# A change to a kernel

A Trainium2 kernel in Tile. Each change is traced through the code before it is run; then its result is given, and at the end why.

## The reference

~~~python
import numpy as np
import jax
import jax.numpy as jnp
def _softmax(x, axis=-1):
    return jax.nn.softmax(x, axis=axis)
def _gelu(x):
    return jax.nn.gelu(x, approximate=True)
def _silu(x):
    return jax.nn.silu(x)
def _sigmoid(x):
    return jax.nn.sigmoid(x)
def _layernorm(x, axis=-1, eps=1e-5):
    m = jnp.mean(x, axis=axis, keepdims=True)
    v = jnp.var(x, axis=axis, keepdims=True)
    return (x - m) / jnp.sqrt(v + eps)
def _scatter_add(tgt, idx, src, axis=0):
    return tgt.at[idx].add(src)
def _segment_sum(src, seg, n):
    return jax.ops.segment_sum(src, seg, n)
kernel_name = 'mk_adj_preln_d2_adj_512_aa432c'
def setup_inputs(seed: int = 0):
    np.random.seed(seed)
    _w = jnp.asarray
    def _rec_inputs():
        import jax
        import jax.numpy as jnp
        _gk = jax.random.key(seed)
        x = -0.0003929 + 0.9999 * jax.random.normal(jax.random.fold_in(_gk, 1), (32, 512, 512), jnp.float32)
        _w = (1.0 + jnp.arange(512, dtype=jnp.float32)) ** -0.5
        _w = _w / _w.mean()
        _pij = jnp.clip(0.03125 * _w[:, None] * _w[None, :], 0.0, 1.0)
        _a = jax.random.uniform(jax.random.fold_in(_gk, 2), (32, 512, 512)) < _pij
        _a = jnp.logical_or(_a, jnp.eye(512, dtype=bool))
        _af = _a.astype(jnp.float32)
        _af = _af * jax.random.uniform(jax.random.fold_in(_gk, 3), (32, 512, 512), jnp.float32, 0.05, 1)
        adj = _af
        _nm = jnp.ones((32, 512), dtype=bool)
        nodemask = jnp.where(_nm, 1.0, 0.0).astype(jnp.float32)
        return x, adj, nodemask
    x, adj, nodemask = _rec_inputs()
    def _L0_gnn_setup():
        import jax, jax.numpy as jnp
        import numpy as np
        EPS = 1e-06
        key = jax.random.key(seed)
        k1, k2, k3 = jax.random.split(key, 3)
        B, N, F, O = (8, 4096, 512, 512)
        x = jax.random.normal(k1, (B, N, F), dtype=jnp.float32)
        adj = jax.random.uniform(k2, (B, N, N), dtype=jnp.float32)
        W = jax.random.normal(k3, (O, 2 * F), dtype=jnp.float32) * (1.0 / np.sqrt(2 * F))
        return {'x': x, 'adj': adj, 'W': W}
    _L0_gnn_all = _L0_gnn_setup()
    _L0_gnn_in = {k: v for k, v in _L0_gnn_all.items() if k in ('W', )}
    del _L0_gnn_all
    def _L1_gnn_setup():
        import jax, jax.numpy as jnp
        import numpy as np
        B, N, IN_DIM, ATT_DIM = (2, 8192, 512, 512)
        key = jax.random.key(seed)
        k1, k2, k3, k4 = jax.random.split(key, 4)
        X = jax.random.normal(k1, (B, N, IN_DIM), dtype=jnp.float32)
        adj = jax.random.uniform(k2, (B, N, N), dtype=jnp.float32)
        mask = jnp.ones((B, N), dtype=jnp.float32)
        Wqk = jax.random.normal(k3, (IN_DIM, 2 * ATT_DIM), dtype=jnp.float32) / np.sqrt(IN_DIM)
        Wv = jax.random.normal(k4, (IN_DIM, IN_DIM), dtype=jnp.float32) / np.sqrt(IN_DIM)
        return {'X': X, 'adj': adj, 'mask': mask, 'Wqk': Wqk, 'Wv': Wv}
    _L1_gnn_all = _L1_gnn_setup()
    _L1_gnn_in = {k: v for k, v in _L1_gnn_all.items() if k in ('Wqk', 'Wv', )}
    del _L1_gnn_all
    return {
        "x": x,
        "adj": adj,
        "nodemask": nodemask,
        "L0_gnn_W": _L0_gnn_in["W"],
        "L1_gnn_Wqk": _L1_gnn_in["Wqk"],
        "L1_gnn_Wv": _L1_gnn_in["Wv"],
    }
def reference(x, adj, nodemask, L0_gnn_W, L1_gnn_Wqk, L1_gnn_Wv):
    import jax
    import jax.numpy as jnp
    def _L0_gnn_ref(x, adj, W):
        import jax, jax.numpy as jnp
        import numpy as np
        EPS = 1e-06
        deg = jnp.sum(adj, axis=-1, keepdims=True)
        agg = jnp.einsum('bij,bjf->bif', adj, x) / jnp.maximum(deg, EPS)
        cat = jnp.concatenate([x, agg], axis=2)
        out = jnp.einsum('bnf,of->bno', cat, W)
        return jax.nn.relu(out)
    def _L1_gnn_ref(X, adj, mask, Wqk, Wv):
        import jax, jax.numpy as jnp
        import numpy as np
        B, N, IN_DIM, ATT_DIM = (2, 8192, 512, 512)
        qk = X @ Wqk
        q, k = jnp.split(qk, 2, axis=-1)
        v = X @ Wv
        att_dim = q.shape[-1]
        inv_scale = 1.0 / jnp.sqrt(jnp.float32(att_dim))
        k_m = k * mask[:, :, None]
        agg = jnp.einsum('bij,bjd->bid', adj, k_m)
        w = inv_scale * mask * jnp.einsum('bid,bid->bi', q, agg)
        L = jax.nn.softmax(w, axis=1)[:, :, None] * v
        return L
    h = jnp.maximum(_layernorm(x, axis=-1), 0.0)
    x = x + _L0_gnn_ref(h, adj, L0_gnn_W)
    h = jnp.maximum(_layernorm(x, axis=-1), 0.0)
    x = x + _L1_gnn_ref(h, adj, nodemask, L1_gnn_Wqk, L1_gnn_Wv)
    return x
~~~

## The kernel

This version passes the check below. Parts that the changes do not touch are left out, as marked.

~~~python
import math
from contextlib import ExitStack
import concourse.bass as bass
import concourse.tile as tile
from concourse import mybir
from concourse.bass import ts
from concourse.masks import make_identity
from concourse._compat import with_exitstack
from concourse.bass_isa import ReduceOp
F32 = mybir.dt.float32
AF = mybir.ActivationFunctionType
ALU = mybir.AluOpType
AX = mybir.AxisListType
P = 128
DEG_EPS = 1e-6
LN_EPS = 1e-5
@with_exitstack
def kernel_body(
    ctx: ExitStack,
    tc: tile.TileContext,
    x: bass.AP,
    adj: bass.AP,
    nodemask: bass.AP,
    w0: bass.AP,
    wqk: bass.AP,
    wv: bass.AP,
    out: bass.AP,
):
    nc = tc.nc
    B, N, F = x.shape
    C = N // P
    H = F // 2
    Q = 4
    R = 32
    assert N == F == 512 and w0.shape[0] == F and wv.shape[1] == F and B > 3
    scale = 1.0 / math.sqrt(wqk.shape[1] // 2)
    const = ctx.enter_context(tc.tile_pool(name="const", bufs=1))
    big = ctx.enter_context(tc.tile_pool(name="big", bufs=1))
    small = ctx.enter_context(tc.tile_pool(name="small", bufs=2))
    dram = ctx.enter_context(tc.tile_pool(name="dram", bufs=2, space=bass.MemoryType.DRAM))
    ps_m = ctx.enter_context(tc.tile_pool(name="ps_m", bufs=8, space=bass.MemoryType.PSUM))
    LEFT = {1: 0, 2: 1, 3: 2, 4: 3, 5: 4, 6: 5, 7: 6}
    RIGHT = {1: 0, 2: 2, 3: 3, 4: 1, 5: 4, 6: 5, 7: 6}
    LEFT_IN = {1: 0, 2: 2, 3: 1, 4: 3, 5: 4, 6: 5, 7: 6}
    PLACE = {2: 0, 3: 1, 4: 2, 7: 3, 1: 4, 6: 5, 5: 6}
    AT = {p: j for j, p in PLACE.items()}
    ORDER = [1, 2, 6, 5, 7, 3, 4]
    def slots(tag, bufs, name, pool=None):
        return (pool or big).tile([P, 7, 2, H], F32, tag=tag, bufs=bufs, name=name)
    def block(name):
        return big.tile([P, 2, H], F32, tag="tmp", bufs=4, name=name)
    def mm_tile(name):
        return ps_m.tile([P, 2, H], F32, tag="m", name=name)
    def add(o, a, b, on=None):
        (on or nc.vector).tensor_tensor(o, a, b, op=ALU.add)
    def sub(o, a, b, on=None):
        (on or nc.vector).tensor_tensor(o, a, b, op=ALU.subtract)
    def copy(o, i):
        nc.scalar.activation(o, i, AF.Copy)
    def left_sums(s, on=None):
        return [
            lambda: add(s(4), s(2), s(3), on), lambda: sub(s(6), s(0), s(2), on),
            lambda: sub(s(5), s(4), s(0), on), lambda: sub(s(2), s(1), s(5), on),
        ]
    def right_sums(s, on=None):
        return [
            lambda: sub(s(4), s(1), s(0), on), lambda: sub(s(6), s(3), s(1), on),
            lambda: sub(s(5), s(3), s(4), on), lambda: sub(s(1), s(2), s(5), on),
        ]
    def of(t):
        return lambda i: t[:, i]
    def product(name, terms, place, finish):
        def m(k, p, first):
            n = 0
            for lt, rt in terms:
                right = rt(k)
                for rc in range(2):
                    for dk in range(2):
                        nc.tensor.matmul(
                            p[:, rc, :],
                            lt[:, LEFT[k], dk, ts(rc, P)],
                            right[:, dk, :],
                            start=first and n == 0,
                            stop=True,
                            skip_group_check=True,
                        )
                        n += 1
                yield
        pp = mm_tile(f"pp_{name}")
        yield from m(1, pp, True)
        c11 = place(0, 0)
        copy(c11, pp)
        pr = mm_tile(f"pr_{name}")
        yield from m(2, pr, True)
        finish(0, 0, c11, pr, c11)
        yield from m(6, pp, False)
        c12 = place(0, 1)
        copy(c12, pp)
        pq = mm_tile(f"pq_{name}")
        yield from m(5, pq, True)
        m5 = block(f"m5_{name}")
        copy(m5, pq)
        yield from m(7, pp, False)
        c22 = place(1, 1)
        copy(c22, pp)
        finish(1, 1, c22, m5, c22)
        yield from m(3, pq, False)
        finish(0, 1, c12, pq, c12)
        yield from m(4, pp, False)
        finish(1, 0, None, pp, None)
    def right(t):
        return lambda k: t[:, RIGHT[k]]
    def run(phase, n, plan):
        for i in range(n):
            if phase is not None:
                next(phase)
            for f in plan.get(i, []):
                f()
        if phase is not None:
            assert next(phase, "end") == "end"
    class Later:
        def __init__(self, tiles, c):
            self.tiles, self.c = tiles, c
        def __getitem__(self, k):
            return self.tiles[self.c][k]
    class Plan(dict):
        def at(self, n, f, *args):
            self.setdefault(n, []).append(lambda: f(*args))
    def by_rows(src):
        t = src.rearrange("(q c r) f -> q r c f", q=Q, c=C)
        return [t[q] for q in range(Q)]
    def load_rows(t, src):
        for q, rows in enumerate(by_rows(src)):
            nc.sync.dma_start(out=t[q * R:(q + 1) * R, :, :], in_=rows)
    def half_tile(name):
        return big.tile([P, 2, 512], F32, tag="n", bufs=2, name=name)
    def half_rows(t, src, h):
        for q, rows in enumerate(by_rows(src)):
            nc.sync.dma_start(out=t[q * R:(q + 1) * R, :, :], in_=rows[:, 2 * h:2 * h + 2, :])
    def exchange(src, name, t=None):
        if t is None:
            t = big.tile([P, 8, P], F32, tag="s", bufs=2, name=name)
        for q in range(Q):
            nc.sync.dma_start(out=t[q * R:(q + 1) * R, :, :], in_=src[:, :, ts(q, P)].rearrange("k r j -> r k j"))
        return t
    mhalf = const.tile([P, C], F32, name="mhalf")
    nc.vector.memset(mhalf, -0.5)
    X, AT_, DEG, W, Y, H1M, H1T, U, TV = ({} for _ in range(9))
    def xu_tile(name):
        return big.tile([P, C * 512], F32, tag="xu", bufs=2, name=name)
    def room_x(b):
        t = xu_tile(f"xu_{b}")
        X[b] = t.rearrange("p (c f) -> p c f", c=C)
        U[b] = t.rearrange("p (k i f) -> p k i f", k=4, i=2)
    def load_x(b):
        room_x(b)
        load_rows(X[b], x[b])
    def norm_tiles(name):
        k = name[0]
        mv = small.tile([P, C, 2], F32, tag=f"mv{k}", name=f"mv{name}")
        rstd = small.tile([P, C], F32, tag=f"rstd{k}", name=f"rstd{name}")
        nmr = small.tile([P, C], F32, tag=f"nmr{k}", name=f"nmr{name}")
        return mv, rstd, nmr
    def statistics(src, t, c, name):
        st = small.tile([P, 6], F32, tag="st", bufs=4, name=f"st{name}_{c}")
        nc.vector.bn_stats(st, src)
        nc.vector.bn_aggr(t[0][:, c, :], st)
    def variance(t, a=0, b=C):
        mv, rstd, nmr = t
        nc.vector.tensor_scalar(rstd[:, a:b], mv[:, a:b, 1], LN_EPS, None, op0=ALU.add)
        nc.gpsimd.tensor_tensor(rstd[:, a:b], rstd[:, a:b], mhalf[:, a:b], op=ALU.pow)
    def shift(t, a=0, b=C):
        mv, rstd, nmr = t
        nc.vector.scalar_tensor_tensor(
            nmr[:, a:b], mv[:, a:b, 0], -1.0, rstd[:, a:b], op0=ALU.mult, op1=ALU.mult
        )
    def normalize(o, i, t, c):
        nc.scalar.activation(o, i, AF.Relu, scale=t[1][:, c:c + 1], bias=t[2][:, c:c + 1])
    def scratch(tag, name):
        return dram.tile([C, P, 512], F32, tag=tag, name=name)
    def halves(d):
        return d.rearrange("(h c) (q r) j -> h (c q) r j", h=2, q=Q)
    class Turned:
        def __init__(self, tag, b):
            self.d = scratch(f"d{tag}", f"d{tag}_{b}")
            self.tag, self.b = tag, b
            self.s = {}
        def read(self, h):
            self.s[h] = exchange(halves(self.d)[h], f"s{self.tag}_{self.b}_{h}")
        def turn(self, h, dst):
            o = dst[:, 2 * h:2 * h + 2, :, :].rearrange("p a b (k r) -> p k (a b) r", r=R)
            nc.vector.transpose(o, self.s.pop(h).rearrange("p k (c r) -> p k c r", r=R))
        def turn_slot(self, h, a, slot):
            o = slot.rearrange("p (b k r) -> p k b r", b=2, r=R)
            nc.vector.transpose(o, self.s[h][:, :, ts(a, 2 * R)].rearrange("p k (c r) -> p k c r", r=R))
    class FrontH:
        def __init__(self, b):
            self.b = b
            self.to = Turned("hT", b)
            self.t = norm_tiles(f"0_{b}")
            self.n = {}
        def load(self, h, t=None):
            self.n[h] = half_tile(f"n_{self.b}_{h}") if t is None else t
            half_rows(self.n[h], x[self.b], h)
        def stats(self, c):
            statistics(self.n[c // 2][:, c % 2, :], self.t, c, f"0_{self.b}")
        def write(self, c):
            v = self.n[c // 2][:, c % 2, :]
            normalize(v, v, self.t, c)
            nc.sync.dma_start(out=self.to.d[c], in_=v)
        def turn(self, h):
            self.to.turn(h, hT)
        def sums(self, i):
            left_sums(of(hT))[i]()
    class FrontA:
        def __init__(self, b):
            self.b = b
            self.to = Turned("aT", b)
            DEG[b] = small.tile([P, C], F32, tag="deg", bufs=4, name=f"deg_{b}")
            self.rdeg = small.tile([P, C], F32, tag="rdeg", name=f"rdeg_{b}")
            self.n = {}
        def load(self, h):
            self.n[h] = half_tile(f"a_{self.b}_{h}")
            half_rows(self.n[h], adj[self.b], h)
        def sum(self, c):
            v = self.n[c // 2][:, c % 2, :]
            nc.scalar.activation(v, v, AF.Copy, accum_out=DEG[self.b][:, c:c + 1])
        def degrees(self, h):
            v = DEG[self.b][:, 2 * h:2 * h + 2]
            nc.vector.tensor_scalar(v, v, DEG_EPS, None, op0=ALU.max)
            nc.vector.reciprocal(self.rdeg[:, 2 * h:2 * h + 2], v)
        def factor(self):
            W[self.b] = small.tile([P, C], F32, tag="wd", bufs=3, name=f"wd_{self.b}")
            nc.gpsimd.tensor_tensor(W[self.b], DEG[self.b], mraw[:, :, self.b], op=ALU.mult)
        def write(self, c):
            v = self.n[c // 2][:, c % 2, :]
            nc.scalar.activation(v, v, AF.Copy, scale=self.rdeg[:, c:c + 1])
            nc.sync.dma_start(out=self.to.d[c], in_=v)
        def turn(self, h):
            if h == 0:
                AT_[self.b] = slots("aT", 1, f"aT_{self.b}")
            self.to.turn(h, AT_[self.b])
        def sums(self, i):
            left_sums(of(AT_[self.b]))[i]()
    class FrontH1:
        def __init__(self, b):
            self.b = b
            self.to = Turned("h1T", b)
            self.t = norm_tiles(f"1_{b}")
            self.x1 = dram.tile([P, 2048], F32, tag="dx1", name=f"dx1_{b}")
        def stats(self, c):
            statistics(X[self.b][:, c, :], self.t, c, f"1_{self.b}")
        def keep(self):
            nc.sync.dma_start(out=self.x1, in_=X[self.b].rearrange("p c f -> p (c f)"))
        def rows(self, c):
            return H1M[self.b][:, 2 * (c // 2):2 * (c // 2) + 2, c % 2, :]
        def write(self, c):
            if c == 0:
                H1M[self.b] = slots("yh", 1, f"h1m_{self.b}")
            normalize(self.rows(c), X[self.b][:, c, :].rearrange("p (a f) -> p a f", a=2), self.t, c)
            nc.sync.dma_start(out=self.to.d[c].rearrange("p (a f) -> p a f", a=2), in_=self.rows(c))
        def mask(self, c):
            nc.scalar.activation(self.rows(c), self.rows(c), AF.Copy, scale=mraw[:, c, self.b:self.b + 1])
        def masked_sums(self, i):
            right_sums(of(H1M[self.b]))[i]()
        def turn(self, h):
            if h == 0:
                H1T[self.b] = big.tile([P, 7, 7, P], F32, tag="h1T", bufs=1, name=f"h1T_{self.b}")
            for a in range(2):
                self.to.turn_slot(h, a, H1T[self.b][:, 2 * h + a, 0:4, :].rearrange("p i f -> p (i f)"))
        def sums(self, i):
            left_sums(lambda s: H1T[self.b][:, s, 0:4, :])[i]()
        def inner_sums(self, i, a, b, s4=None):
            swap = {0: 0, 1: 2, 2: 1, 3: 3, 4: 4, 5: 5, 6: 6}
            s = lambda n: H1T[self.b][:, a:b, swap[n], :]
            if i == 3 and s4 is not None:
                sub(s4[:, a:b, :], s(1), s(5))
            else:
                left_sums(s)[i]()
    class Stream:
        def __init__(self):
            self.d = dram.tile([7, P, 2, H], F32, tag="dw1", bufs=1, name="dw1")
            self.tiles = []
            self.n = 0
        def load(self):
            k = ORDER[self.n % 7]
            t = big.tile([P, 2, H], F32, tag="w1", bufs=4, name=f"w1_{self.n}")
            nc.sync.dma_start(out=t, in_=self.d[RIGHT[k]])
            self.tiles.append((k, t))
            self.n += 1
        def take(self, k):
            want, t = self.tiles.pop(0)
            assert want == k
            return t
    def into(t):
        def finish(r, c, o, p, s):
            if s is None:
                copy(t[:, 2 * r + c, :, :], p)
            else:
                add(o, p, s)
        return (lambda r, c: t[:, 2 * r + c, :, :]), finish
    def layer0_y(b):
        y = Y[b] = slots("yh", 1, f"y_{b}")
        return product(f"y_{b}", [(hT, right(w2R))], *into(y))
    def layer0_out(b, w1):
        def place(r, c):
            return block(f"o_{b}_{r}{c}")
        def finish(r, c, o, p, s):
            dst = X[b][:, 2 * r:2 * r + 2, ts(c, H)]
            if s is not None:
                add(o, p, s)
                p = o
            nc.vector.scalar_tensor_tensor(dst, p, 0.0, dst, op0=ALU.max, op1=ALU.add)
        return product(f"o_{b}", [(hT, w1), (AT_[b], right(Y[b]))], place, finish)
    def layer1_u(b):
        return product(f"u_{b}", [(AT_[b], right(H1M[b]))], *into(U[b]))
    def layer1_tv(b):
        t = TV[b] = tv
        left = H1T[b]
        def m(k, banks, first):
            for half in ((2, 1), (3, 0)):
                for n in half:
                    if first:
                        banks[n] = mm_tile(f"ptv_{b}_{k}_{n}")
                    for i, p in enumerate(range(2 * n, min(2 * n + 2, 7))):
                        j = AT[p]
                        nc.tensor.matmul(
                            banks[n][:, :, ts(i, P)],
                            left[:, LEFT[k], LEFT_IN[j], :],
                            mvR[:, RIGHT[k], RIGHT[j], :, :],
                            start=first and i == 0,
                            stop=True,
                            skip_group_check=True,
                        )
                yield half
        def part(o, n):
            first = [0, 4, 8, 10][n] + (2 if n < 2 else 3) * (o % 2)
            return t[:, o // 2, :, first:first + min(2, 7 - 2 * n), :].rearrange("p w b f -> p w (b f)")
        def parts(k, banks, first, use):
            for half in m(k, banks, first):
                yield
                for n in half:
                    use(n, banks[n][:, :, 0:P * min(2, 7 - 2 * n)])
        def keep(o):
            return lambda n, p: copy(part(o, n), p)
        def plus(o):
            return lambda n, p: add(part(o, n), p, part(o, n))
        pp, pr, pq, m5 = {}, {}, {}, {}
        def keep5(n, p):
            m5[n] = block(f"m5_tv_{b}_{n}")[:, :, 0:P * min(2, 7 - 2 * n)]
            copy(m5[n], p)
        yield from parts(1, pp, True, keep(0))
        yield from parts(2, pr, True, plus(0))
        yield from parts(6, pp, False, keep(1))
        yield from parts(5, pq, True, keep5)
        yield from parts(7, pp, False, lambda n, p: add(part(3, n), p, m5[n]))
        yield from parts(3, pq, False, plus(1))
        yield from parts(4, pp, False, keep(2))
    def layer1_one(b, which, held=None):
        t = TV[b] = tv
        left = H1T[b]
        def m(k, banks, first):
            for n in range(2):
                if first:
                    banks[n] = mm_tile(f"pw_{which}_{b}_{k}_{n}").rearrange("p a f -> p (a f)")
                for i, p in enumerate(range(4 * n, min(4 * n + 4, 7))):
                    j = AT[p]
                    s = LEFT[k]
                    nc.tensor.matmul(
                        banks[n][:, ts(i, P)],
                        held[:, s, :] if held is not None and j == 3 else left[:, s, LEFT_IN[j], :],
                        mvR[:, RIGHT[k], RIGHT[j], which, :],
                        start=first and i == 0,
                        stop=True,
                        skip_group_check=True,
                    )
                yield n
        def part(o, n):
            rows = t[:, o // 2, which]
            if n == 0:
                return rows[:, 0:8, :].rearrange("p (n c i) f -> p n c i f", n=2, c=2)[:, :, o % 2]
            return rows[:, 8 + 3 * (o % 2):11 + 3 * (o % 2), :]
        def like(n, p):
            if n == 0:
                return p.rearrange("p (n i f) -> p n i f", n=2, i=2)
            return p[:, 0:3 * P].rearrange("p (i f) -> p i f", f=P)
        def parts(k, banks, first, use):
            for n in m(k, banks, first):
                yield
                use(n, like(n, banks[n]))
        def keep(o):
            return lambda n, p: copy(part(o, n), p)
        def plus(o):
            return lambda n, p: add(part(o, n), p, part(o, n))
        pp, pr, pq, m5 = {}, {}, {}, {}
        def keep5(n, p):
            m5[n] = like(n, block(f"m5_w_{which}_{b}_{n}").rearrange("p a f -> p (a f)"))
            copy(m5[n], p)
        yield from parts(1, pp, True, keep(0))
        yield from parts(2, pr, True, plus(0))
        yield from parts(6, pp, False, keep(1))
        yield from parts(5, pq, True, keep5)
        yield from parts(7, pp, False, lambda n, p: add(part(3, n), p, m5[n]))
        yield from parts(3, pq, False, plus(1))
        yield from parts(4, pp, False, keep(2))
    def layer1_v(b, blocks):
        def finish(r, c, o, p, s):
            if s is not None:
                add(o, p, s)
                p = o
            blocks[r, c] = p
        lt = H1T[b][:, :, 0:4, :].rearrange("p s (d r) f -> p s d (r f)", d=2)
        def rt(k):
            return mvR[:, RIGHT[k], 0:4, 1, :].rearrange("p (d e) f -> p d e f", d=2)
        return product(f"v_{b}", [(lt, rt)], lambda r, c: block(f"v_{b}_{r}{c}"), finish)
    class Post:
        def __init__(self, b, f1):
            self.b, self.f1 = b, f1
            self.acc = small.tile([P, C], F32, tag="acc", name=f"acc_{b}")
            self.w = small.tile([P, C], F32, tag="w", name=f"w_{b}")
            self.e = small.tile([P, C], F32, tag="e", name=f"e_{b}")
            self.sm = small.tile([P, C], F32, tag="sm", name=f"sm_{b}")
            for n in ("top", "gtop", "ntop", "es", "gs", "rs"):
                setattr(self, n, small.tile([P, 1], F32, tag=n, name=f"{n}_{b}"))
            self.n = {}
        def recombine(self, i, rows, which, on=None):
            def s(j):
                p = PLACE[j]
                first, step = (4 + p, 3) if p >= 4 else (4 * (p // 2) + p % 2, 2)
                t = TV[self.b][:, :, which, first:first + step + 1:step, :]
                return t if rows is None else t[:, rows]
            o, x1, x2 = [(2, 1, 2), (1, 1, 6), (5, 1, 5), (3, 5, 3), (6, 1, 7), (7, 5, 7), (4, 6, 4)][i]
            add(s(o), s(x1), s(x2), on)
        def row(self, c, which):
            return TV[self.b][:, c // 2, which, 4 * (c % 2):4 * (c % 2) + 4, :].rearrange("p i f -> p (i f)")
        def dot(self, c):
            v = self.row(c, 0).rearrange("p (a f) -> p a f", a=2)
            u = U[self.b][:, 2 * (c // 2):2 * (c // 2) + 2, c % 2, :]
            nc.vector.scalar_tensor_tensor(
                v, v, 1.0, u, op0=ALU.mult, op1=ALU.mult, accum_out=self.acc[:, c:c + 1]
            )
        def scores(self):
            nc.vector.tensor_tensor(self.w, self.acc, W[self.b], op=ALU.mult)
            nc.vector.tensor_reduce(self.top, self.w, AX.X, ALU.max)
        def maximum(self):
            nc.gpsimd.partition_all_reduce(self.gtop, self.top, channels=P, reduce_op=ReduceOp.max)
        def shift(self):
            nc.vector.tensor_scalar(self.ntop, self.gtop, -1.0, None, op0=ALU.mult)
        def exponents(self):
            nc.scalar.activation(self.e, self.w, AF.Exp, bias=self.ntop)
        def row_sum(self):
            nc.vector.tensor_reduce(self.es, self.e, AX.X, ALU.add)
            nc.gpsimd.partition_all_reduce(self.gs, self.es, channels=P, reduce_op=ReduceOp.add)
        def weights(self):
            nc.vector.reciprocal(self.rs, self.gs)
            nc.vector.tensor_scalar(self.sm, self.e, self.rs, None, op0=ALU.mult)
        def apply(self, c):
            v = self.row(c, 1)
            nc.scalar.activation(v, v, AF.Copy, scale=self.sm[:, c:c + 1])
        def half(self, h):
            return TV[self.b][:, h, 1, 0:8, :].rearrange("p i f -> p (i f)")
        def add_x1(self, h):
            nc.gpsimd.dma_start(out=self.half(h), in_=self.f1.x1[:, ts(h, 1024)], accum_op=ALU.add)
        def load_x1(self):
            self.o = xu_tile(f"out_{self.b}").rearrange("p (c f) -> p c f", c=C)
            nc.sync.dma_start(out=self.o.rearrange("p c f -> p (c f)"), in_=self.f1.x1)
        def finish(self, r, c):
            v = self.blocks[r, c]
            for a in range(2):
                o = self.o[:, 2 * r + a, ts(c, H)]
                nc.vector.scalar_tensor_tensor(
                    o, v[:, a, :], self.sm[:, 2 * r + a:2 * r + a + 1], o, op0=ALU.mult, op1=ALU.add
                )
        def store_block(self, r, c):
            for q, dst in enumerate(by_rows(out[self.b])):
                (nc.scalar if q % 2 else nc.sync).dma_start(
                    out=dst[:, 2 * r:2 * r + 2, ts(c, H)], in_=self.o[q * R:(q + 1) * R, 2 * r:2 * r + 2, ts(c, H)]
                )
        def store(self, h):
            v = self.half(h).rearrange("p (c f) -> p c f", c=2)
            for q, dst in enumerate(by_rows(out[self.b])):
                nc.sync.dma_start(out=dst[:, 2 * h:2 * h + 2, :], in_=v[q * R:(q + 1) * R])
    wide = const.tile([P, 14, 2, H], F32, name="wide")
    w2R, hT = wide[:, 0:7], wide[:, 7:14]
    tv = const.tile([P, 2, 2, 14, P], F32, name="tv")
    def weight_source(src):
        return src.rearrange("(k r) j -> k r j", r=R)
    def turn_right(t, h, k, dst):
        nc.vector.transpose(
            dst[:, 2 * k + h, :, :].rearrange("p b (k r) -> p k b r", r=R),
            t[:, :, ts(k, 2 * R)].rearrange("p k (c r) -> p k c r", r=R),
        )
    def turn_rows(t, h, dst, ordered):
        t = t.rearrange("p k (a r) -> p k a r", r=R)
        if ordered:
            for q in range(2):
                o = dst.rearrange("p a (c q r) -> p q c a r", c=C, q=Q)[:, 2 * h + q]
                nc.vector.transpose(o, t[:, q * 4:(q + 1) * 4, :, :])
        else:
            nc.vector.transpose(dst[:, :, ts(h, H)].rearrange("p a (k r) -> p k a r", r=R), t)
    mraw = const.tile([P, C, B], F32, name="mraw")
    def in_order(t):
        return t.rearrange("p (c q r) -> p q c r", c=C, q=Q)
    def natural(t):
        return t.rearrange("p (q c r) -> p q c r", c=C, q=Q)
    held = {}
    def turn_chunk(src, c, name):
        p = held[name, c] = mm_tile(f"{name}_{c}").rearrange("p a f -> p (a f)")
        for k in range(C):
            nc.tensor.transpose(p[:, ts(k, P)], src[:, ts(k, P)], held["identity"])
    def keep_chunk(dst, c, name, by=copy):
        by(
            dst[:, 2 * (c // 2):2 * (c // 2) + 2, :, ts(c % 2, P)],
            held.pop((name, c)).rearrange("p (a b i) -> p a b i", a=2, b=2),
        )
    FH, FA, F1 = {}, {}, {}
    stream = Stream()
    mv_shape = [P, 7, 7, 2, P]
    def mv_tile(name):
        return big.tile(mv_shape, F32, tag="mv", bufs=1, name=name)
    def chain(p, f, n):
        p.at(n(2), f.keep)
        p.at(n(0), f.stats, 2)
        p.at(n(0), shift, f.t, 0, 2)
        p.at(n(0), f.write, 0)
        p.at(n(1), f.stats, 3)
        p.at(n(1), variance, f.t, 2, 4)
        p.at(n(1), f.write, 1)
        p.at(n(2), shift, f.t, 2, 4)
        p.at(n(3), f.write, 2)
        p.at(n(3), f.mask, 0)
        p.at(n(4), f.write, 3)
        p.at(n(4), f.mask, 1)
        p.at(n(5), f.masked_sums, 0)
        p.at(n(5), f.mask, 2)
        p.at(n(6), f.mask, 3)
    def start():
        late = big.tile([P, 7, 7, P], F32, tag="h1T", bufs=1, name="late").rearrange("p s i f -> p (s i f)")
# ... lines 539 to 544 left out
        for h in range(2):
            half_rows(X[0][:, 2 * h:2 * h + 2, :], x[0], h)
            s2.append(exchange(weight_source(w0[:, F:2 * F])[8 * h:8 * h + 8], f"sw2_{h}"))
        fa = FA[0] = FrontA(0)
        fa.load(0)
        fa.load(1)
        room = mv_tile("room").rearrange("p s i a f -> p (s i a f)")
        def rows16(n):
            return room[:, n:n + 2048].rearrange("p (k f) -> p k f", f=P)
        w1R = room[:, 0:3584].rearrange("p (s b f) -> p s b f", s=7, b=2)
        s1 = exchange(weight_source(w0[:, 0:F]), "sw1", rows16(3584))
        fh = FH[1] = FrontH(1)
        for h in range(2):
            fh.load(h, room[:, 9728 + 1024 * h:9728 + 1024 * (h + 1)].rearrange("p (c f) -> p c f", c=2))
        sq = exchange(weight_source(wqk[:, 0:F]), "swq", rows16(5632))
        sk = exchange(weight_source(wqk[:, F:2 * F]), "swk", rows16(7680))
# ... lines 561 to 565 left out
        load_rows(wvN, wv)
        spare = mm_tile("spare").rearrange("p a f -> p (a f)")
        for n in range(9):
            nc.tensor.matmul(spare, still[:, 0:P], still, start=True, stop=True)
        t = norm_tiles("0_0")
        h0 = hT
        def chunk(c):
            return block(f"h_{c}").rearrange("p a f -> p (a f)")
        v = {}
        def normal(c):
            v[c] = chunk(c)
            nc.scalar.activation(
                in_order(v[c]), natural(X[0][:, c, :]), AF.Relu, scale=t[1][:, c:c + 1], bias=t[2][:, c:c + 1]
            )
# ... lines 580 to 596 left out
        r2, l0 = right_sums(of(w2R)), left_sums(of(h0))
        a0 = AT_[0] = slots("aT", 1, "aT_0")
        rows = {}
        def scale_a(c):
            rows[c] = block(f"a_{c}").rearrange("p a f -> p (a f)")
            nc.scalar.activation(
                in_order(rows[c]), natural(fa.n[c // 2][:, c % 2, :]), AF.Copy, scale=fa.rdeg[:, c:c + 1]
            )
# ... lines 605 to 609 left out
        for c in range(2, 4):
            p.at(0, turn_chunk, Later(v, c), c, "h")
            p.at(0, keep_chunk, h0, c, "h", copy if c == 2 else nc.vector.tensor_copy)
        p.at(0, l0[0])
        p.at(0, l0[2])
# ... lines 615 to 637 left out
        for f in right_sums(of(Y[0])):
            f()
        fb = FA[1] = FrontA(1)
        p = Plan()
        p.at(0, keep_chunk, a0, 2, "a")
# ... lines 643 to 666 left out
        def mask_order():
            nc.vector.tensor_copy(in_order(mask_by), natural(mask_sb))
        def mask_turn():
            m = held["pmk"] = mm_tile("pmk").rearrange("p a f -> p (a f)")[:, 0:C * B].rearrange("p (c b) -> p c b", c=C)
            for c in range(C):
                nc.tensor.transpose(m[:, c, :], mask_by[:, ts(c, P)], identity[:B, :B])
        def mask_keep():
            copy(mraw, held["pmk"])
# ... lines 675 to 682 left out
        def multiply(d):
            m = held["m", d] = mm_tile(f"pm_{d}")
            for a in range(C):
                nc.tensor.matmul(
                    m.rearrange("p a f -> p (a f)"), wqT[:, a, ts(d, P)], wkT[:, a, :],
                    start=(a == 0), stop=(a == C - 1),
                )
        def place(d, which, src):
            nc.scalar.activation(
                mv[:, 2 * (d // 2):2 * (d // 2) + 2, 2 * (d % 2):2 * (d % 2) + 2, which, :],
                src.rearrange("p (a b f) -> p a b f", a=2, b=2), AF.Copy, scale=1.0 if which else scale,
            )
        def outer(s):
            return mv[:, s, 0:4, :, :].rearrange("p i a f -> p (i a f)")
        def inner(s):
            return mv[:, :, s, :, :].rearrange("p s a f -> p s (a f)")
# ... lines 699 to 722 left out
    with tc.manual_schedule(engines=engines):
        weights, mvR, values = start()
        post = None
        for i in range(B):
# ... lines 727 to 730 left out
            if i > 0:
# ... lines 732 to 740 left out
                if i == 1:
# ... lines 742 to 749 left out
                    FH[3] = FrontH(3)
                    p.at(12, FH[3].load, 0)
                    p.at(13, FH[3].load, 1)
                f1 = F1[i - 1]
                for k in range(4):
# ... lines 755 to 762 left out
                for k in range(4):
                    p.at(2 + k, f1.inner_sums, k, 0, 7)
                if 1 < i and i + 2 < B:
                    fh = FH[i + 2]
                    late = i == 2
                    if late:
                        p.at(3, fh.load, 0)
                        p.at(5, fh.load, 1)
                    for c in range(C):
                        p.at((6 if late else 3) + c, fh.stats, c)
                        p.at([11, 12, 13, 13][c] if late else 10 + c, fh.write, c)
                    p.at(9 if late else 7, variance, fh.t)
                    p.at(10 if late else 9, shift, fh.t)
                if more:
                    th = FH[i + 1]
                    p.at(6 if i == 2 else 4, th.to.read, 1)
                    p.at(11, th.turn, 0)
                if 1 < i and i + 2 < B:
                    fa = FA[i + 2] = FrontA(i + 2)
                    p.at(12, fa.load, 0)
                p.at(12, f.stats, 0)
                p.at(12, f.stats, 1)
# ... lines 785 to 792 left out
                if last:
                    p.at(1, FA[i].factor)
                p.at(3, shift, f.t, 2, 4)
                for c in range(C):
                    p.at([2, 3, 5, 6][c], f.write, c)
                    p.at(8 + c, f.mask, c)
                p.at(1, f.keep)
                for k in range(4):
                    p.at([10, 12, 12, 12][k], f.masked_sums, k)
                if 1 < i and i + 2 < B:
                    p.at(1, fa.load, 1)
                    for h in range(2):
                        for c in range(2):
                            p.at(4 + 4 * h + 2 * c, fa.sum, 2 * h + c)
                        p.at(8 + 4 * h, fa.degrees, h)
                if i == 1:
                    fa = FA[3] = FrontA(3)
                    p.at(11, fa.load, 0)
                    p.at(13, fa.load, 1)
                    fh = FH[3]
                    for c in range(C):
                        p.at(4 + c, fh.stats, c)
                        p.at(9 + c, fh.write, c)
                    p.at(7, variance, fh.t)
                    p[9].insert(0, lambda t=fh.t: shift(t))
                if more:
                    p.at(3, th.turn, 1)
# ... lines 820 to 823 left out
                if not last:
                    for k in range(7):
                        p.at(12 + k // 4, post.recombine, k, 0, 0)
                    run(layer1_tv(i - 1), 14, p)
                else:
                    t_plan, v_plan = Plan(), Plan()
                    for n, fs in p.items():
                        (t_plan if n < 7 else v_plan)[2 * n % 14] = fs
                    for k in range(7):
                        v_plan.at(1 + 2 * (k // 4), post.recombine, k, None, 0)
# ... lines 834 to 840 left out
            if more:
                p.at(0, f.turn, 0)
                p.at(1, f.turn, 1)
                p.at(2, FA[i + 1].to.read, 0)
                p.at(3, FA[i + 1].to.read, 1)
                for n in range(4):
                    p.at(0, stream.load)
            if i == 0:
                fh = FH[2]
                p[0].insert(0, lambda: FA[1].write(2))
                p[0].insert(1, lambda: FA[1].write(3))
                p.at(1, fh.load, 1)
                for c in range(C):
                    p.at(3 + c, fh.stats, c)
                p.at(6, variance, fh.t)
                for d in range(C):
                    p.at(1 + d, values[d])
                p.at(6, weights[0])
            elif more:
# ... lines 860 to 869 left out
                elif i + 2 < B:
                    for c in range(C):
                        p.at(c, fa.write, c)
                if 1 < i and i + 3 < B:
                    FH[i + 3] = FrontH(i + 3)
                    p.at(6, FH[i + 3].load, 0)
            else:
                p.at(0, f.turn, 0)
# ... lines 878 to 882 left out
                s4 = big.tile([P, 8, P], F32, tag="s", bufs=2, name="s4")
# ... lines 884 to 890 left out
            if more:
                p = Plan()
                fb = FA[i + 1]
                p.at(2, fb.turn, 0)
                p.at(3, fb.turn, 1)
                p.at(4, fb.sums, 0)
                p.at(4, fb.sums, 2)
                p.at(1, load_x, i + 1)
                if i + 2 < B:
                    p.at(5, FH[i + 2].to.read, 0)
                if i > 0:
                    p.at(0, post.shift)
                    p.at(1, post.exponents)
                    p.at(2, post.row_sum)
                    p.at(4, post.weights)
                    for k in range(7):
                        p.at(3 + k // 2, post.recombine, k, None, 1)
                p.at(2, FA[i].factor)
                if i == 0:
                    p.at(0, shift, fh.t)
                    for c in range(C):
                        p.at([3, 4, 5, 5][c], fh.write, c)
                    for k in range(1, 4):
                        p.at(3 + k, weights[k])
                    FA[2] = FrontA(2)
                    p.at(5, FA[2].load, 0)
                    p.at(6, FA[2].load, 1)
                elif i == 1:
                    p.at(0, fa.degrees, 1)
                    for c in range(C):
                        p.at(2 + c, fa.write, c)
                    FH[4] = FrontH(4)
                elif i + 3 < B:
                    p.at(0, FH[i + 3].load, 1)
                run(layer0_y(i + 1), 7, p)
        final = Post(B - 1, F1[B - 1])
        p = Plan()
        for k in range(7):
            p.at(3 + k, post.recombine, k, None, 1)
        final.load_x1()
        for c in range(C):
            p.at(10 + c, post.apply, c)
        p.at(11, post.add_x1, 0)
        p.at(13, post.add_x1, 1)
        p.at(2, lambda: add(mvR[:, :, 1, 1, :], mvR[:, :, 4, 1, :], mvR[:, :, 0, 1, :]))
        for k in range(7):
            p.at(12 + k // 4, final.recombine, k, 0, 0)
        p.at(13, final.dot, 0)
        p.at(13, final.dot, 1)
        run(layer1_one(B - 1, 0, s4), 14, p)
        final.blocks = {}
        p = Plan()
        for k in range(7):
            p.at(0, final.recombine, k, 1, 0)
        p.at(0, final.dot, 2)
        p.at(0, final.dot, 3)
        p.at(0, final.scores)
        p.at(0, final.maximum)
        p.at(3, post.store, 0)
        p.at(5, post.store, 1)
        p.at(3, final.shift)
        p.at(4, final.exponents)
        p.at(4, final.row_sum)
        p.at(4, final.weights)
        p.at(4, final.finish, 0, 0)
        p.at(5, final.store_block, 0, 0)
        p.at(5, final.finish, 1, 1)
        p.at(5, final.store_block, 1, 1)
        p.at(6, final.finish, 0, 1)
        run(layer1_v(B - 1, final.blocks), 7, p)
        final.store_block(0, 1)
        final.finish(1, 0)
        final.store_block(1, 0)
_INS = ['x', 'adj', 'nodemask', 'L0_gnn_W', 'L1_gnn_Wqk', 'L1_gnn_Wv']
_OUTS = [((32, 512, 512), 'float32')]
def kernel(**inputs):
    import numpy as _np
    import concourse.bacc as _bacc
    import concourse.tile as _tile
    from concourse import mybir as _mybir
    from concourse.bass_utils import run_bass_kernel_spmd as _run
    nc = _bacc.Bacc("TRN2", target_bir_lowering=False, num_devices=1)
    arrays, args = {}, []
    for name in _INS:
        a = _np.ascontiguousarray(inputs[name])
        arrays[f"in_{name}_dram"] = a
        args.append(nc.dram_tensor(f"in_{name}_dram", a.shape, _mybir.dt.from_np(a.dtype), kind="ExternalInput").ap())
    for i, (shape, dtype) in enumerate(_OUTS):
        dt = _mybir.dt.from_np(_np.dtype(dtype))
        args.append(nc.dram_tensor(f"out_{i}_dram", shape, dt, kind="ExternalOutput").ap())
    with _tile.TileContext(nc) as tc:
        kernel_body(tc, *args)
    r = _run(nc, [arrays], core_ids=[0])
    got = tuple(r.results[0][f"out_{i}_dram"] for i in range(len(_OUTS)))
    return got[0]
~~~

## The check

Each version is built for the chip and then run in the instruction-level simulator with its race detector on. The run must end, and the outputs must be finite and agree with the reference within bounds. A version can fail by a data race, a semaphore race, a deadlock, NaN or inf, wrong values, a read of memory that it has not written, or a refusal by the build. The simulator fills memory that was never written with NaN and refuses most reads of bytes that still belong to an earlier tile. Tile gives a tile its slot at its first write; tiles of one tag take their slots in the order in which the code first writes them, while other ready work may be reordered; a deadlock over slots is found when the kernel is built.

## Change 1, to the kernel above

~~~diff
--- before.py
+++ after.py
@@ -38,7 +38,8 @@
     big = ctx.enter_context(tc.tile_pool(name="big", bufs=1))
     small = ctx.enter_context(tc.tile_pool(name="small", bufs=2))
     dram = ctx.enter_context(tc.tile_pool(name="dram", bufs=2, space=bass.MemoryType.DRAM))
-    ps_m = ctx.enter_context(tc.tile_pool(name="ps_m", bufs=8, space=bass.MemoryType.PSUM))
+    ps_m = ctx.enter_context(tc.tile_pool(name="ps_m", bufs=6, space=bass.MemoryType.PSUM))
+    ps_r = ctx.enter_context(tc.tile_pool(name="ps_r", bufs=2, space=bass.MemoryType.PSUM))
     LEFT = {1: 0, 2: 1, 3: 2, 4: 3, 5: 4, 6: 5, 7: 6}
     RIGHT = {1: 0, 2: 2, 3: 3, 4: 1, 5: 4, 6: 5, 7: 6}
     LEFT_IN = {1: 0, 2: 2, 3: 1, 4: 3, 5: 4, 6: 5, 7: 6}
@@ -51,6 +52,8 @@
         return big.tile([P, 2, H], F32, tag="tmp", bufs=4, name=name)
     def mm_tile(name):
         return ps_m.tile([P, 2, H], F32, tag="m", name=name)
+    def seed_tile(name):
+        return ps_r.tile([P, 2, H], F32, tag="r", name=name)
     def add(o, a, b, on=None):
         (on or nc.vector).tensor_tensor(o, a, b, op=ALU.add)
     def sub(o, a, b, on=None):
@@ -69,7 +72,7 @@
         ]
     def of(t):
         return lambda i: t[:, i]
-    def product(name, terms, place, finish):
+    def product(name, terms, place, finish, seed=False):
         def m(k, p, first):
             n = 0
             for lt, rt in terms:
@@ -88,18 +91,31 @@
                 yield
         pp = mm_tile(f"pp_{name}")
         yield from m(1, pp, True)
-        c11 = place(0, 0)
-        copy(c11, pp)
-        pr = mm_tile(f"pr_{name}")
-        yield from m(2, pr, True)
-        finish(0, 0, c11, pr, c11)
-        yield from m(6, pp, False)
-        c12 = place(0, 1)
-        copy(c12, pp)
-        pq = mm_tile(f"pq_{name}")
-        yield from m(5, pq, True)
-        m5 = block(f"m5_{name}")
-        copy(m5, pq)
+        if seed:
+            pr = seed_tile(f"pr_{name}")
+            copy(pr, pp)
+            pq = mm_tile(f"pq_{name}")
+            yield from m(5, pq, True)
+            m5 = block(f"m5_{name}")
+            copy(m5, pq)
+            yield from m(6, pp, False)
+            c12 = place(0, 1)
+            copy(c12, pp)
+            yield from m(2, pr, False)
+            finish(0, 0, None, pr, None)
+        else:
+            c11 = place(0, 0)
+            copy(c11, pp)
+            pr = mm_tile(f"pr_{name}")
+            yield from m(2, pr, True)
+            finish(0, 0, c11, pr, c11)
+            yield from m(6, pp, False)
+            c12 = place(0, 1)
+            copy(c12, pp)
+            pq = mm_tile(f"pq_{name}")
+            yield from m(5, pq, True)
+            m5 = block(f"m5_{name}")
+            copy(m5, pq)
         yield from m(7, pp, False)
         c22 = place(1, 1)
         copy(c22, pp)
@@ -313,7 +329,7 @@
             nc.vector.scalar_tensor_tensor(dst, p, 0.0, dst, op0=ALU.max, op1=ALU.add)
         return product(f"o_{b}", [(hT, w1), (AT_[b], right(Y[b]))], place, finish)
     def layer1_u(b):
-        return product(f"u_{b}", [(AT_[b], right(H1M[b]))], *into(U[b]))
+        return product(f"u_{b}", [(AT_[b], right(H1M[b]))], *into(U[b]), seed=b + 1 == B)
     def layer1_tv(b):
         t = TV[b] = tv
         left = H1T[b]
@@ -321,7 +337,7 @@
             for half in ((2, 1), (3, 0)):
                 for n in half:
                     if first:
-                        banks[n] = mm_tile(f"ptv_{b}_{k}_{n}")
+                        banks[n] = (seed_tile if n < 2 and k != 1 else mm_tile)(f"ptv_{b}_{k}_{n}")
                     for i, p in enumerate(range(2 * n, min(2 * n + 2, 7))):
                         j = AT[p]
                         nc.tensor.matmul(
@@ -393,13 +409,22 @@
         def plus(o):
             return lambda n, p: add(part(o, n), p, part(o, n))
         pp, pr, pq, m5 = {}, {}, {}, {}
+        def seed(n, p):
+            pr[n] = seed_tile(f"pr_{which}_{b}_{n}").rearrange("p a f -> p (a f)")
+            copy(like(n, pr[n]), p)
         def keep5(n, p):
             m5[n] = like(n, block(f"m5_w_{which}_{b}_{n}").rearrange("p a f -> p (a f)"))
             copy(m5[n], p)
-        yield from parts(1, pp, True, keep(0))
-        yield from parts(2, pr, True, plus(0))
-        yield from parts(6, pp, False, keep(1))
-        yield from parts(5, pq, True, keep5)
+        if b + 1 == B:
+            yield from parts(1, pp, True, seed)
+            yield from parts(5, pq, True, keep5)
+            yield from parts(6, pp, False, keep(1))
+            yield from parts(2, pr, False, keep(0))
+        else:
+            yield from parts(1, pp, True, keep(0))
+            yield from parts(2, pr, True, plus(0))
+            yield from parts(6, pp, False, keep(1))
+            yield from parts(5, pq, True, keep5)
         yield from parts(7, pp, False, lambda n, p: add(part(3, n), p, m5[n]))
         yield from parts(3, pq, False, plus(1))
         yield from parts(4, pp, False, keep(2))
@@ -412,7 +437,7 @@
         lt = H1T[b][:, :, 0:4, :].rearrange("p s (d r) f -> p s d (r f)", d=2)
         def rt(k):
             return mvR[:, RIGHT[k], 0:4, 1, :].rearrange("p (d e) f -> p d e f", d=2)
-        return product(f"v_{b}", [(lt, rt)], lambda r, c: block(f"v_{b}_{r}{c}"), finish)
+        return product(f"v_{b}", [(lt, rt)], lambda r, c: block(f"v_{b}_{r}{c}"), finish, seed=True)
     class Post:
         def __init__(self, b, f1):
             self.b, self.f1 = b, f1
@@ -471,10 +496,10 @@
                 nc.vector.scalar_tensor_tensor(
                     o, v[:, a, :], self.sm[:, 2 * r + a:2 * r + a + 1], o, op0=ALU.mult, op1=ALU.add
                 )
-        def store_block(self, r, c):
+        def store_block(self, r, a, b):
             for q, dst in enumerate(by_rows(out[self.b])):
                 (nc.scalar if q % 2 else nc.sync).dma_start(
-                    out=dst[:, 2 * r:2 * r + 2, ts(c, H)], in_=self.o[q * R:(q + 1) * R, 2 * r:2 * r + 2, ts(c, H)]
+                    out=dst[:, 2 * r:2 * r + 2, a:b], in_=self.o[q * R:(q + 1) * R, 2 * r:2 * r + 2, a:b]
                 )
         def store(self, h):
             v = self.half(h).rearrange("p (c f) -> p c f", c=2)
@@ -909,11 +934,11 @@
                 if i == 0:
                     p.at(0, shift, fh.t)
                     for c in range(C):
-                        p.at([3, 4, 5, 5][c], fh.write, c)
+                        p.at([4, 4, 5, 6][c], fh.write, c)
                     for k in range(1, 4):
                         p.at(3 + k, weights[k])
                     FA[2] = FrontA(2)
-                    p.at(5, FA[2].load, 0)
+                    p.at(6, FA[2].load, 0)
                     p.at(6, FA[2].load, 1)
                 elif i == 1:
                     p.at(0, fa.degrees, 1)
@@ -953,14 +978,13 @@
         p.at(4, final.row_sum)
         p.at(4, final.weights)
         p.at(4, final.finish, 0, 0)
-        p.at(5, final.store_block, 0, 0)
+        p.at(5, final.store_block, 0, 0, H)
         p.at(5, final.finish, 1, 1)
-        p.at(5, final.store_block, 1, 1)
         p.at(6, final.finish, 0, 1)
         run(layer1_v(B - 1, final.blocks), 7, p)
-        final.store_block(0, 1)
+        final.store_block(0, H, 2 * H)
         final.finish(1, 0)
-        final.store_block(1, 0)
+        final.store_block(1, 0, 2 * H)
 _INS = ['x', 'adj', 'nodemask', 'L0_gnn_W', 'L1_gnn_Wqk', 'L1_gnn_Wv']
 _OUTS = [((32, 512, 512), 'float32')]
 def kernel(**inputs):
~~~

### Trace

**Step 1. The hunks in order.**
- Pools: `ps_m` goes from 8 to 6 buffers; `ps_r` with 2 is new. Both are PSUM, with tiles of `[P, 2, 256]` F32, one bank each.
- `seed_tile`: tag `"r"` in `ps_r`.
- `product`: new argument `seed`. The seeded branch runs k in the order 1, 5, 6, 2, then 7, 3, 4; `pr` is filled by `copy(pr, pp)`.
- `layer1_u`: seeded only for b = B-1. `layer1_v`: always seeded.
- `layer1_tv`: banks n = 0, 1 of k = 2 and k = 5 come from tag `"r"`.
- `layer1_one`: for b = B-1, order 1, 5, 6, 2 with a `seed` callback.
- `store_block(r, a, b)`: a column range; the store of (1, 1) is merged into the last one.
- Plan for i = 0: `fh.write` moves from steps [3, 4, 5, 5] to [4, 4, 5, 6]; `FA[2].load(0)` moves from 5 to 6.

**Step 2. PSUM space.** 6 + 2 = 8 banks of 2 KiB, which is the whole 16 KiB of a partition. It fits exactly.

**Step 3. Does a matmul add onto a ScalarE seed?** In the seeded branch `copy(pr, pp)` is a ScalarE write, and `m(2, pr, False)` gives `start=first and n == 0`, False on all four matmuls. The Trainium skill's PSUM page says that ScalarE writes leave the written-bits alone, and that a matmul without the first flag adds where the bit is set and overwrites where it is clear. If any r bank had a clear bit, M1 would be lost there. So the bits of both r banks must be traced.

The writers of tag `"r"` are `layer1_tv`, then the three seeded products. In `layer1_tv`, k = 2, the halves go (2, 1), (3, 0), so `pr[1]` then `pr[0]` are r tiles. For n = 1, p runs over 2, 3; for n = 0, over 0, 1: two blocks each. Block i = 0 has `start=True`: it clears the bank and writes `[:, :, 0:128]`, columns 0–127 and 256–383. Block i = 1 writes `[:, :, 128:256]`, the other 256 columns, without a start. All 512 columns end with their bits set. The stationary operand is `left[:, LEFT[k], LEFT_IN[j], :]` with 128 columns, so all four quadrants are covered. `pr[1]` and `pr[0]` are live together, so they occupy both r slots; `pq[1]`, `pq[0]` repeat it at k = 5. Banks n = 2, 3 (n = 3 only half full) stay in `ps_m`, so no partly written tile reaches an r bank.

**Step 4. Does anything clear those bits before the seeds?** `run(layer1_tv(i - 1), 14, p)` executes for each i > 0 that is not last. The last trip takes the `else` with two plans; the run calls are in lines left out, but `layer1_one` for b = B-2 takes the unseeded arm, whose tiles are `mm_tile`. After the last `layer1_tv`, tag `"r"` is used only by `pr_u_31` (1 tile), `pr_0_31_n` (2 tiles) and `pr_v_31` (1 tile), none with a start. Bits stay set, whichever slot each lands in. In `layer1_one`, n = 1 seeds 3 × 128 = 384 columns and multiplies into the same 384; the rest is neither read nor cleared. The suspicion closes on `seed_tile if n < 2 and k != 1`.

**Step 5. Arithmetic of the new order.** `pp` runs M1, +M6, +M7, +M4 as before. c11 = M1 + M2 is now `pr`. `m5` is copied from `pq` before `m(3, pq, False)`; `c12` is taken after M6 and before M7. c22 is M1+M6+M7+M5, and c12 adds M5+M3. The four results are unchanged. The operands come by k through `right(...)` or `rt(k)`, not from the ordered `Stream`, whose `take` would assert; `layer0_out`, which takes `w1`, stays unseeded.

**Step 6. Are operands of k = 5 ready earlier?** `layer1_u(31)` uses `AT_` sums, shown in the preceding `layer0_y` plan at step 4 in part (0 and 2), and `masked_sums`, in an earlier plan. `layer1_one(31, 0)` and `layer1_v` have no H1T sums in their printed plans. The only write to `mvR` is `which` 1 at step 2, read later by `layer1_v`. The `layer1_u` plan of the last trip is partly left out; nothing printed there feeds slot 4.

**Step 7. Consumer timing in `layer1_v`.** Step 0: M1. Step 1: seed, M5. Step 2: `m5`, M6. Step 3: `c12`, M2. Step 4: `finish(0, 0, None, pr, None)` sets `blocks[0, 0] = pr`, then M7, then the plan's `final.finish(0, 0)` finds it. Step 5: (1, 1) exists; step 6: (0, 1); the end: (1, 0). The new operand `v[:, a, :]` is one PSUM tensor on VectorE with `o` from SBUF; one PSUM tensor input is legal. In `layer1_u`, `finish` with `s is None` copies `pr` to U slot 0.

**Step 8. `layer1_one` by hand.** `use` runs at the following `next`. Step 0: M1 n = 0; step 1: seed 0, M1 n = 1; step 2: seed 1, M5 n = 0. K = 6 adds to `pp[0]` at step 4, after its seed read in code. K = 2 is steps 6–7, its copies at 7–8. `final.recombine` for rows 0 starts at step 12; M3's second `plus` runs at the head of step 12. In time. `like(n, pr[n])` and `p` share shapes: `[P,2,2,128]` and `[P,3,128]`.

**Step 9. Slots.** In `layer1_tv`, tag `"m"` holds `pp` × 4 and `pq[2]`, `pq[3]`: 6 live. `pq[2]` waits for `pr[2]`, read by `plus(0)` earlier in code. Tag `"r"`: `pq[1]` waits for `pr[1]`, likewise read earlier. No cycle. In products two m tiles are live, seeded or not. Start-up tiles: `turn_chunk` is followed by `keep_chunk`; the bodies of `weights` and `values` are left out, so their peak cannot be counted. `tmp`: the seeded product needs three blocks where it needed four.

**Step 10. Moved writes at i = 0.** At step 5 `FH[2].to.read(0)` is registered before the writes and reads chunks 0, 1, both written at step 4. `read(1)` comes in trip 1, after chunk 3 at step 6. The loads at step 6 are registered after `fh.write`, so the `n` halves have their last readers earlier in code; key 6 is inside 7 steps.

**Step 11. Stores.** (0, 0:256), (0, 256:512), (1, 0:512) cover all output; the last follows both `finish(1, 1)` and `finish(1, 0)`.

**Step 12. Weighing.** No fault was found in the printed lines. The riskiest new access is the unstarted matmul onto a ScalarE seed; it is closed by `layer1_tv` setting every column of both r banks, with no start there later. What remains is the start-up peak of tag `"m"` in unseen lines, which would show as a deadlock. The forecast is a pass.

Verdict before the run: it passes the check (chance of passing: 85 in 100).

### Result

The version passed the check. It also gave the right result on a Trainium2 chip.

## Why change 1 passed

A near version produced NaN or inf:

~~~text
NonfiniteError: dhT_2_474 has 16384 nan elements, 50%
~~~

From that version to this one:

~~~diff
--- before.py
+++ after.py
@@ -935,5 +935,5 @@
                     p.at(0, shift, fh.t)
                     for c in range(C):
-                        p.at([4, 5, 6, 6][c], fh.write, c)
+                        p.at([4, 4, 5, 6][c], fh.write, c)
                     for k in range(1, 4):
                         p.at(3 + k, weights[k])
~~~

The easiest place to break was the moved list of `fh.write` in the i = 0 plan. `p.at(5, FH[i + 2].to.read, 0)` is registered before the `if i == 0:` block, and `run` executes the functions of one step in list order. A write placed at step 5 is therefore traced after that read, and the read cannot depend on it. `read(0)` covers chunks 0 and 1 (`h=2` over C = 4). With `[4, 4, 5, 6]` both are written at step 4.

The near version's `[4, 5, 6, 6]` puts `write(1)` at step 5, behind the read. The message fits: one DMA of `exchange` reads 8 × 32 × 128 = 32768 elements, and chunk 1 owns 4 of the 8 k rows, which is 16384, or 50%. The tile `dhT_2` is that of `FH[2]`; the message does not name the chunk, but of the two that `read(0)` covers only chunk 1 is written behind it. The earlier kernel was protected by `[3, 4, 5, 5]`. The rule comes from the code's order, and the message confirms it.

The ScalarE seeds also hold: `layer1_tv` sets all 512 columns of both `"r"` banks, and no later `"r"` tile gets a start. The Trainium skill's PSUM page says such a matmul then adds.

The trace in hindsight. Step 10 decided it: it notes that `read(0)` is registered before the writes and that both chunks are "written at step 4", exactly where the near version failed. Step 3 closes the other real risk, the written-bits under the seeds, but one clause of it does not hold: `pr[1]` and `pr[0]` need not be live together, because `use` reads `pr[1]` before the code first writes `pr[0]`. It is `pq[1]` and `pq[0]`, both kept from k = 5 to k = 3, that must occupy both `"r"` slots, so the conclusion stands.

Step 9 is false in one clause: "the seeded product needs three blocks where it needed four" holds for `layer1_v` only. In `layer1_u`, `place` points into U, so it takes one block, `m5`, before and after.

Steps 4, 6 and 9 lean on left-out lines: the last trip's runs, part of the `layer1_u` plan, and the start-up tiles. The pass settles the open doubt about the start-up peak of tag `"m"` with six buffers, since the build found no deadlock. The correct chip result supports the seeding there too.

To carry over. When writes in a step plan are moved later, list every read of the same DRAM scratch with its step, and within one step compare the order of the `p.at` calls: a read registered ahead of its write sees unwritten bytes.
